# A change to a kernel

A Trainium2 kernel in raw Bass. Each change is traced through the code before it is run; then its result is given, and at the end why.

## The inputs

From the reference program:

~~~python
kernel_name = 'mk_vit_tower_d1_tok_img2048_r4_c12fca'
~~~

The reference program's inputs, by name, type and shape:

~~~text
x: float32 [8, 256, 64, 2]
L0_tok_log_dt: float32 [256]
L0_tok_B_ri: float32 [256, 64, 2]
L0_tok_inv_A_real: float32 [256, 64]
L0_tok_A_imag: float32 [256, 64]
L0_attn_w_in: float32 [2048, 512]
L0_attn_w_param: float32 [2064, 512]
L0_attn_w_out: float32 [512, 1024]
L0_ffn_Wr: float32 [32, 512]
L0_ffn_br: float32 [32]
L0_ffn_W1: float32 [32, 256, 512]
L0_ffn_W2: float32 [32, 512, 256]
L0_ffn_Ws1: float32 [512, 512]
L0_ffn_Ws2: float32 [512, 512]
~~~

## The kernel

This version passes the check below. Parts that the changes do not touch are left out, as marked.

~~~python
import numpy as np
import concourse.bass as bass
from concourse import mybir
from contextlib import ExitStack
F32 = mybir.dt.float32
I32 = mybir.dt.int32
U32 = mybir.dt.uint32
ALU = mybir.AluOpType
ACT = mybir.ActivationFunctionType
AX = mybir.AxisListType
P = 128
NB, NH, D = 8, 256, 512
NT = NB * NH // P
J = 8
HEADS, DS, DH = 16, 64, 64
NCK = 16
KT = D // P
EXP, MH, TOPK, GROUPS, GTOP = 32, 256, 6, 8, 4
GSZ = EXP // GROUPS
SCALE = 2.5
EPS = 1e-5
CAP = NT * P + P
def wait_alone(engine, sem, value, counted):
    engine.wait_ge(sem, value)
    if not isinstance(value, int):
        engine.sem_inc(counted, 1)
class Steps:
    def __init__(self, engine, sem, per_tile=0, counted=None):
        self.engine, self.sem, self.per_tile, self.counted = engine, sem, per_tile, counted
        self.base, self.n = 0, 0
    def start(self, tile):
        self.base, self.n = tile * self.per_tile, 0
    def link(self, instruction, alone=False):
        self.n += 1
        instruction.then_inc(self.sem, 1)
        if alone:
            wait_alone(self.engine, self.sem, self.base + self.n, self.counted)
        else:
            self.engine.wait_ge(self.sem, self.base + self.n)
    def end(self):
        assert self.n == self.per_tile, (self.n, self.per_tile)
def build(nc, t):
    ctx = ExitStack()
    with ctx:
        def sb(name, shape, dt=F32):
            return ctx.enter_context(nc.sbuf_tensor(name, shape, dt))
        def sem(name):
            return ctx.enter_context(nc.semaphore(name))
        w_bx = sb("w_bx", [P, KT, HEADS * P])
        w_c = sb("w_c", [P, KT, HEADS * DS])
        w_r = sb("w_r", [P, KT, HEADS * DH])
        w_dt = sb("w_dt", [P, KT, P])
# ... lines 53 to 57 left out
        ident = sb("ident", [P, P])
        m_gt = sb("m_gt", [P, P])
        m_le = sb("m_le", [P, P])
        m_lt = sb("m_lt", [P, P])
        ones = sb("ones", [P, P])
        diag = sb("diag", [P, J])
        iota = sb("iota", [P, EXP])
# ... lines 65 to 81 left out
        bx = sb("bx", [P, P * HEADS])
        ct = sb("ct", [DS, P * HEADS])
        gt = sb("gt", [P, 8, P])
        rd = sb("rd", [P, NCK, P])
        e0 = sb("e0", [DS, NB, P])
        xp = sb("xp", [P, NCK, DH])
        bd = sb("bd", [P, NB, DS])
        st = sb("st", [DS, NB, DH])
        us = sb("us", [P, KT, P])
        dr = sb("dr", [P, 4, NCK])
# ... lines 92 to 95 left out
        var = sb("var", [P, 2, 2])
        s_rt = sb("s_rt", [P, 3, EXP])
        oh = sb("oh", [P, 2, TOPK, EXP])
        gp = sb("gp", [P, 9, GROUPS])
        gsum = sb("gsum", [P, 4])
        gix = sb("gix", [P, 8], U32)
        top = sb("top", [P, 8])
        tix = sb("tix", [P, 8], U32)
        tixf = sb("tixf", [P, 2, 8])
        msk = sb("msk", [P, EXP])
        macc = sb("macc", [P, EXP])
        posf = sb("posf", [P, 8])
        table = sb("table", [1, 2, P + EXP], I32)
        experts = sb("experts", [1, 2, EXP], I32)
        first_rows = sb("first_rows", [P, 2])
        number = sb("number", [P, 1])
        behind = sb("behind", [P, EXP])
        pick = sb("pick", [P, 4, TOPK], U32)
        gnow = sb("gnow", [P, 4, TOPK])
        slot_now = sb("slot_now", [P, TOPK], U32)
        chosen = sb("chosen", [P, NT, 8])
        place_in = sb("place_in", [P, NT, 8])
        gate = sb("gate", [P, NT, 8])
        bank = [ctx.enter_context(nc.psum_tensor(f"bank{i}", [P, 512], F32)) for i in range(8)]
        lists = nc.dram_tensor("expert_rows", [EXP * CAP, D], F32, kind="Internal").ap()
        results = nc.dram_tensor("expert_results", [NT * P * TOPK + P, D], F32, kind="Internal").ap()
        h3_dram = nc.dram_tensor("h_and_shared", [NT, P, D], F32, kind="Internal").ap()
        s_pre = sem("s4d_inputs_loaded")
        loaded = {n: sem(f"{n}_loaded") for n in ("w_dt", "w_bx", "w_c", "w_r", "w_o", "w_rt", "w_s1", "w_s2", "br")}
        s_cin = sem("c_loaded")
        s_out = sem("out_stored")
        s_h3 = sem("h3_stored")
        s_scat = sem("rows_scattered")
        k_const = sem("constants_ready")
        pool_step = sem("pool_prologue_step")
        dve_pre = sem("dve_prologue_step")
        s_exps = sem("prologue_exps")
        z_ready = sem("z_powers_ready")
        fv_step, fp_step, fa_step = sem("front_dve_step"), sem("front_pool_step"), sem("front_act_step")
        v_ready, w_ready = sem("v_ready"), sem("w_ready")
        hgen_done, hT_ready, htok_done = sem("hgen_done"), sem("hT_ready"), sem("htok_done")
        xn_ready, xnT_done, xnT_ready = sem("xn_ready"), sem("xnT_done"), sem("xnT_ready")
        mv_step, ma_step = sem("main_dve_step"), sem("main_act_step")
        dtraw_done, dtin_ready, sp_ready, dt_ready = (sem(n) for n in ("dtraw_done", "dtin_ready", "sp_ready", "dt_ready"))
        bx_done, bx_copied, c_done, c_copied = (sem(n) for n in ("bx_done", "bx_copied", "c_done", "c_copied"))
        res_done, sigmoid_ready, silu_step, g_ready = (sem(n) for n in ("res_done", "sigmoid_ready", "silu_step", "g_ready"))
        sigma_done, decay_ready, rd_ready = (sem(n) for n in ("sigma_done", "decay_ready", "rd_ready"))
        e0_done, e0_ready, d_done, e_ready, em_ready = (sem(n) for n in ("e0_done", "e0_ready", "d_done", "e_ready", "em_ready"))
        bxtr_done, xp_ready, scores_done, p_ready, cts_ready = (sem(n) for n in ("bxtr_done", "xp_ready", "scores_done", "p_ready", "cts_ready"))
        st_done, st_ready, y_done, yg_ready, out_done, xn2_ready = (sem(n) for n in ("st_done", "st_ready", "y_done", "yg_ready", "out_done", "xn2_ready"))
        tv_step, ta_step = sem("tail_dve_step"), sem("tail_act_step")
        x2T_done, x2T_ready, logits_done, rexp2_ready, lsum_ready = (sem(n) for n in ("x2T_done", "x2T_ready", "logits_done", "router_exp_ready", "logits_ready"))
        up_done, us_ready, down_done, h3_ready = (sem(n) for n in ("up_done", "us_ready", "down_done", "h3_ready"))
        mask_ready, rank_done, slot_ready = (sem(n) for n in ("mask_ready", "rank_done", "slot_ready"))
        out_tiles = [t["out"][c] for c in range(NB)]
        block = ctx.enter_context(nc.Block())
        waited_dve, waited_pool, waited_sp, waited_pe = (sem(f"waited_{e}") for e in ("dve", "pool", "sp", "pe"))
        pre = bx[:, 0:5 * P].rearrange("p (k x) -> p k x", k=5)
        tmp = rd[:, :, :].rearrange("p (a b) i -> p a (b i)", a=16)
        ct_hd = ct[:, :].rearrange("p (t q par) -> p t q par", q=8, par=2)
        ct_ck = ct[:, :].rearrange("p (c hh i) -> p c hh i", c=NB, hh=2)
        bx_hd = bx[:, :].rearrange("p (t h) -> p t h", h=HEADS)
        bx_ck = bx[:, :].rearrange("p (k i) -> p k i", i=P)
        rd_half = rd[:, :, :].rearrange("p (c hh) i -> p c hh i", hh=2)
        WB = 4
        w_exp = [w_bx[:, 0, :], w_bx[:, 1, :]]
        w_exp += [w_o[:, 4 * i:4 * i + 4, :].rearrange("p k d -> p (k d)") for i in range(2)]
        w1 = [w_exp[par][:, 0:KT * MH].rearrange("p (k m) -> p k m", k=KT) for par in range(WB)]
        w2 = [w_exp[par][:, KT * MH:].rearrange("p (k d) -> p k d", k=MH // P) for par in range(WB)]
        x_ring, y_ring = w_bx[:, 2, :], w_bx[:, 3, :]
        xs, xsT, hu = xn[:, :], xT, us[:, 0:2, :]
        CB = 4
        comb = [w[:, :, :].rearrange("p k n -> p (k n)") for w in (w_c, w_r, w_bx[:, 0:2, :], w_bx[:, 2:4, :])]
        zeros_ready, zeros_in = sem("zeros_ready"), sem("zeros_stored")
        counts_done, tiles_ready, sums_done, first_rows_ready, turned, table_ready = (sem(n) for n in (
            "counts_done", "tiles_ready", "sums_done", "first_rows_ready", "rows_turned", "table_ready"))
        tb_step, rings_done = sem("table_step"), sem("rings_done")
        w_first, w_in = sem("first_experts_loaded"), [sem(f"expert_weights_loaded{i}") for i in range(4)]
        x_in, xs_ready, trx_done, xsT_ready = (sem(n) for n in ("x_tile_loaded", "xs_ready", "xs_transposed", "xsT_ready"))
        h_done, relu_step, hu_ready = (sem(n) for n in ("h_done", "relu_step", "hu_ready"))
        y2_done, y_ready, y_out, y_free = (sem(n) for n in ("expert_y_done", "expert_y_ready", "expert_y_stored", "y_slots_freed"))
        gate_ready, pick_step = sem("gates_ready"), sem("pick_step")
        pick_ready, got_h3 = sem("picks_ready"), [sem(f"h3_loaded{i}") for i in range(CB)]
        got = [sem(f"results_gathered{i}") for i in range(CB)]
        comb_step, o_ready = sem("combine_step"), sem("out_tile_ready")
        o_out = [sem(f"out_tile_stored{i}") for i in range(CB)]
        RING = 4
        def expert_of(engine, e):
            return (engine.value_load(experts[0:1, 0, bass.ds(e, 1)], min_val=0, max_val=NT * TOPK + EXP),
                    engine.value_load(experts[0:1, 1, bass.ds(e, 1)], min_val=1, max_val=NT))
        def all_tiles(engine):
            before, own = expert_of(engine, EXP - 1)
            return engine.snap(before + own)
        def list_row(engine, tile):
            return engine.value_load(table[0:1, 0, bass.ds(tile, 1)], min_val=0, max_val=EXP * CAP - P)
        def result_row(engine, tile):
            return engine.value_load(table[0:1, 1, bass.ds(tile, 1)], min_val=0, max_val=NT * P * TOPK)
        def slot_of(tile):
            return bass.ds((tile % RING) * D, D)
        @block.sync
        def _(sp):
            sp.dma_start(pre, t["s4d"]).then_inc(s_pre, 16)
            sp.dma_start(c_in[:, :, :], t["c_tiles"][0]).then_inc(s_cin, 16)
            for dst, name in ((w_dt, "w_dt"), (w_bx, "w_bx"), (w_c, "w_c"), (w_r, "w_r"), (w_o, "w_o"),
                              (w_rt, "w_rt"), (w_s1, "w_s1"), (w_s2, "w_s2")):
                sp.dma_start(dst[:, :, :], t[name]).then_inc(loaded[name], 16)
            sp.dma_start(brow[:, :], t["br"]).then_inc(loaded["br"], 16)
            def load_c(g):
                wait_alone(sp, w_ready, g, waited_sp)
                sp.dma_start(c_in[:, :, :], tile_of(t["c_tiles"], g)).then_inc(s_cin, 16)
            def store_h3(g):
                wait_alone(sp, h3_ready, g + 1, waited_sp)
                sp.dma_start(tile_of(h3_dram, g), h2[:, :]).then_inc(s_h3, 16)
            sp.wait_ge(zeros_ready, 1)
            with sp.Fori(0, EXP) as e:
                sp.dma_start(lists.rearrange("(e r) d -> e r d", e=EXP)[bass.ds(e, 1), 0:P, :].rearrange("o r d -> (o r) d"),
                             x2T[:, :, :].rearrange("p k t -> p (k t)")).then_inc(zeros_in, 16)
            load_c(1)
# ... lines 214 to 231 left out
            def load_x(tile):
                row = list_row(sp, tile)
                wait_alone(sp, xs_ready, tile + 1, waited_sp)
                wait_alone(sp, x_in, 16 * (tile + 1), waited_sp)
                sp.dma_start(x_ring[:, slot_of(tile)], lists[bass.ds(row, P), :]).then_inc(x_in, 16)
            def store_y(tile):
                row = result_row(sp, tile)
                wait_alone(sp, y_ready, tile + 2, waited_sp)
                wait_alone(sp, y_out, 16 * (tile + 1), waited_sp)
                sp.dma_start(results[bass.ds(row, P), :], y_ring[:, slot_of(tile)]).then_inc(y_out, 16)
                sp.sem_inc(y_free, 1)
# ... lines 243 to 252 left out
            def load_h3(g, par):
                sp.dma_start(comb[par][:, 6 * D:7 * D], tile_of(h3_dram, g)).then_inc(got_h3[par], 16)
            def store_out(four, par):
                wait_alone(sp, o_ready, CB * four + par + 1, waited_sp)
                for c in range(NB):
                    sp.dma_start(out_tiles[c][bass.ds((CB * four + par) * 16, 16), :],
                                 comb[par][16 * c:16 * c + 16, 7 * D:8 * D]).then_inc(o_out[par], 16)
# ... lines 260 to 270 left out
        def _(pool):
            step = Steps(pool, pool_step)
            for m in (ident, m_gt, m_le, m_lt, ones):
                pool.memset(m[:, :], 0.0 if m is ident else 1.0)
            pool.memset(diag[:, :], 1.0)
            pool.iota(number[:, :], pattern=[[1, 1]], base=0, channel_multiplier=1,
# ... lines 277 to 281 left out
            pool.affine_select(out=ident[:, :], in_=ident[:, :], compare_op=ALU.not_equal, fill=1.0,
                               base=0, pattern=[[-1, P]], channel_multiplier=1)
            pool.affine_select(out=m_gt[:, :], in_=m_gt[:, :], compare_op=ALU.is_gt, fill=0.0,
                               base=0, pattern=[[-1, P]], channel_multiplier=1)
            pool.affine_select(out=m_le[:, :], in_=m_le[:, :], compare_op=ALU.is_ge, fill=0.0,
# ... lines 287 to 293 left out
            def front(g):
                fs = Steps(pool, fp_step, 7, waited_pool)
                fs.start(g)
                pool.wait_ge(s_cin, (g + 1) * 16)
                if not (isinstance(g, int) and g == 0):
                    wait_alone(pool, hgen_done, g, waited_pool)
                C = lambda i: c_in[:, i, :].rearrange("p (j c) -> p j c", j=J)
                Q = lambda i: q[:, i, bass.ds(g * J, J)].unsqueeze(2).broadcast_to([P, J, NB])
# ... lines 302 to 308 left out
                W = lambda i: w0[:, i, :, :].unsqueeze(3).broadcast_to([P, J, NB, 8])
                Z = lambda i: z64[:, i, bass.ds(g * J, J), :].unsqueeze(2).broadcast_to([P, J, NB, 8])
                T = lambda i: tp[:, i, :].rearrange("p (j c a) -> p j c a", j=J, c=NB)
                for i, (za, zb, op) in enumerate(((0, 1, ALU.subtract), (1, 0, ALU.add))):
                    pool.tensor_tensor(T(0), W(0), Z(za), ALU.mult)
                    fs.link(pool.tensor_tensor(T(1), W(1), Z(zb), ALU.mult))
                    for hh in range(2):
                        lanes = slice(64 * hh, 64 * hh + 64)
                        V = lambda k: tp[lanes, k, :].rearrange("p (j m par) -> p j par m", j=J, par=2)
# ... lines 318 to 323 left out
            def dt_tri(g):
                pool.wait_ge(dt_ready, g + 1)
                if not (isinstance(g, int) and g == 0):
                    pool.wait_ge(y_done, 2 * g)
                pool.tensor_tensor(rd[:, :, :], m_le[:, :].unsqueeze(1).broadcast_to([P, NCK, P]),
                                   dr[:, 3, :].unsqueeze(2).broadcast_to([P, NCK, P]), ALU.mult).then_inc(rd_ready, 1)
            def causal(g):
                for k in range(4):
                    wait_alone(pool, e_ready, 4 * g + k + 1, waited_pool)
                    part = rd[:, 4 * k:4 * k + 4, :]
                    pool.affine_select(out=part, in_=part, compare_op=ALU.is_ge, fill=0.0, base=0,
                                       pattern=[[0, 4], [1, P]], channel_multiplier=-1).then_inc(em_ready, 1)
            def scatter(g):
                wait_alone(pool, slot_ready, g + 1, waited_pool)
                for k in range(TOPK):
                    pool.indirect_dma_start(
                        out=lists, out_offset=bass.IndirectOffsetOnAxis(ap=slot_now[:, k:k + 1], axis=0),
                        in_=xn2[:, :], in_offset=None).then_inc(s_scat, 16)
                pool.wait_ge(s_scat, 16 * TOPK * (g + 1))
            pool.wait_ge(z_ready, 1)
            front(0)
            def iteration(g, first=False, last=False):
                if not last:
                    front(g + 1)
                dt_tri(g)
                causal(g)
                if not first:
                    scatter(g - 1)
            pool.wait_ge(z_ready, 2)
# ... lines 353 to 366 left out
            def gather(four, par):
                wait_alone(pool, pick_ready, CB * four + par + 1, waited_pool)
                for k in range(TOPK):
                    pool.indirect_dma_start(out=comb[par][:, D * k:D * k + D], out_offset=None, in_=results[0:NT * P * TOPK, :],
                                            in_offset=bass.IndirectOffsetOnAxis(ap=pick[:, par, k:k + 1], axis=0)).then_inc(got[par], 16)
# ... lines 372 to 375 left out
        def _(act):
            nc.scalar.preload_act_table_set("natural_log_exp_and_others")
            act.wait_ge(s_pre, 16)
            act.activation(tmp[:, 0, :], pre[:, 0, :], ACT.Exp)
            act.activation(tmp[:, 1, :], pre[:, 2, :], ACT.Exp).then_inc(s_exps, 1)
            def front_h(g):
                act.wait_ge(hgen_done, g + 1)
                src = bank[6][:, :].rearrange("p (j hh c a) -> p j hh c a", j=J, hh=2, c=NB)
                for hh in range(2):
                    for a in range(KT):
                        last = act.activation(xT[:, a, :].rearrange("p (c hh j) -> p hh c j", hh=2, j=J)[:, hh],
                                              src[:, :, hh, :, a].rearrange("p j c -> p c j"), ACT.Copy)
                last.then_inc(hT_ready, 1)
            def front_x(g):
                act.wait_ge(xnT_done, g + 1)
                act.activation(xT[:, :, :], bank[6][:, :].rearrange("p (k t) -> p k t", k=KT), ACT.Copy).then_inc(xnT_ready, 1)
            def copy_bx(g, k):
                act.wait_ge(bx_done, 4 * g + k + 1)
                act.activation(bx_hd[:, :, 4 * k:4 * k + 4], bank[1 + k % 2][:, :].rearrange("p (h t) -> p t h", h=4),
                               ACT.Copy).then_inc(bx_copied, 1)
            def main(g, tail):
                ms = Steps(act, ma_step, 1)
                ms.start(g)
                copy_bx(g, 0)
                act.wait_ge(dtin_ready, g + 1)
                ms.link(act.activation(dr[:, 2, :], dr[:, 1, :], ACT.Exp))
                act.activation(dr[:, 2, :], dr[:, 2, :], ACT.Ln, bias=1.0).then_inc(sp_ready, 1)
                ms.end()
                for k in range(1, 4):
                    copy_bx(g, k)
                for b in range(2):
                    act.wait_ge(c_done, 2 * g + b + 1)
                    for par in range(2):
                        last = act.activation(ct_hd[:, :, 4 * b:4 * b + 4, par],
                                              bank[1 + b][64 * par:64 * par + 64, :].rearrange("p (q t) -> p t q", q=4), ACT.Copy)
                    last.then_inc(c_copied, 1)
                if tail:
                    act.wait_ge(x2T_done, g)
                    act.activation(x2T[:, :, :], bank[3][:, :].rearrange("p (k t) -> p k t", k=KT), ACT.Copy).then_inc(x2T_ready, 1)
                ss = Steps(act, silu_step, 4)
                ss.start(g)
                for b in range(2):
                    act.wait_ge(res_done, 2 * g + b + 1)
                    part = gt[:, 4 * b:4 * b + 4, :]
                    ss.link(act.activation(part, bank[1 + b][:, :].rearrange("p (q t) -> p q t", q=4), ACT.Exp, scale=-1.0))
                    ss.link(act.activation(part, part, ACT.Ln, bias=1.0))
                    act.activation(part, part, ACT.Exp, scale=-1.0).then_inc(sigmoid_ready, 1)
                ss.end()
                if tail:
                    tail_a(g - 1)
                act.wait_ge(sigma_done, g + 1)
                act.activation(dcy[:, :], bank[0][:, 0:NCK], ACT.Exp, scale=-1.0).then_inc(decay_ready, 1)
                act.wait_ge(e0_done, g + 1)
                for b in range(2):
                    last = act.activation(e0[:, 4 * b:4 * b + 4, :], bank[4][DS * b:DS * b + DS, :].rearrange("p (c i) -> p c i", c=4),
                                          ACT.Exp, scale=-1.0)
                last.then_inc(e0_ready, 1)
                for k in range(4):
                    act.wait_ge(d_done, 4 * g + k + 1)
                    act.activation(rd[:, 4 * k:4 * k + 4, :], bank[5 - k % 2][:, :].rearrange("p (c i) -> p c i", c=4),
                                   ACT.Exp, scale=-1.0).then_inc(e_ready, 1)
            def tail_a(g):
                act.wait_ge(lsum_ready, g + 1)
                act.activation(s_rt[:, 1, :], s_rt[:, 0, :], ACT.Exp, scale=-1.0).then_inc(rexp2_ready, 1)
                act.wait_ge(up_done, g + 1)
                ts = Steps(act, ta_step, 1)
                ts.start(g)
                ts.link(act.activation(us[:, :, :], bank[3][:, :].rearrange("p (k t) -> p k t", k=KT), ACT.Relu))
                ts.end()
                act.activation(us[:, :, :], us[:, :, :], ACT.Square).then_inc(us_ready, 1)
            def copy_st(g):
                act.wait_ge(st_done, g + 1)
                for half in range(2):
                    last = act.activation(st[:, :, :].rearrange("p (n half) h -> p half n h", half=2)[:, half],
                                          bank[0][DS * half:DS * half + DS, 0:DH * NB // 2].rearrange("p (n h) -> p n h", h=DH), ACT.Copy)
                last.then_inc(st_ready, 1)
            front_h(0)
            front_x(0)
            def iteration(g, first=False, last=False):
                main(g, not first)
                if not last:
                    front_h(g + 1)
                copy_st(g)
                if not last:
                    front_x(g + 1)
            iteration(0, first=True)
            act.wait_ge(zeros_in, 16 * EXP)
            with act.Fori(1, NT - 1) as g:
                iteration(g)
            iteration(NT - 1, last=True)
            act.wait_ge(x2T_done, NT)
            act.activation(x2T[:, :, :], bank[3][:, :].rearrange("p (k t) -> p k t", k=KT), ACT.Copy).then_inc(x2T_ready, 1)
            tail_a(NT - 1)
            def copy_x(tile):
                act.wait_ge(trx_done, tile + 1)
                act.activation(xsT[:, :, :], bank[2][:, :].rearrange("p (k t) -> p k t", k=KT), ACT.Copy).then_inc(xsT_ready, 1)
# ... lines 472 to 481 left out
        def _(dve):
            step = Steps(dve, dve_pre)
            L = step.link
# ... lines 485 to 487 left out
            T = lambda i: tmp[:, i, :]
# ... lines 489 to 516 left out
            def cmul(link, o, a, b, s, minus=False):
                tt(s[0], a[0], b[0], ALU.mult)
                tt(s[1], a[1], b[1], ALU.mult)
                tt(s[2], a[0], b[1], ALU.mult)
                link(tt(s[3], a[1], b[0], ALU.mult))
                tt(o[0], s[0], s[1], ALU.subtract)
                link(tt(o[1], s[2], s[3], ALU.add))
# ... lines 524 to 558 left out
            def v_gen(g):
                fs = Steps(dve, fv_step, 6)
                fs.start(g)
                for i in range(2):
# ... lines 563 to 596 left out
            def front_ln(g):
                dve.wait_ge(htok_done, g + 1)
                dve.tensor_copy(h_new[:, :], bank[6][:, :]).then_inc(hnew_step, 1)
                dve.wait_ge(hnew_step, g + 1)
                layernorm(g, 0, h_new[:, :], xn[:, :], xn_ready)
            def dt_in(g):
                ms = Steps(dve, mv_step, 2)
                ms.start(g)
                dve.tensor_copy(h_cur[:, :], h_new[:, :])
                dve.wait_ge(dtraw_done, g + 1)
                sc = tv[:, 0:P].rearrange("p (k j) -> p k j", j=J)
                ms.link(tt(sc, bank[0][:, 0:P].rearrange("p (k j) -> p k j", j=J),
                           diag[:, :].unsqueeze(1).broadcast_to([P, NCK, J]), ALU.mult))
                ms.link(dve.tensor_reduce(dr[:, 0, :], sc, AX.X, ALU.add))
                stt(dr[:, 1, :], dr[:, 0, :], -1.0, dr[:, 0, :], ALU.mult, ALU.min).then_inc(dtin_ready, 1)
                ms.end()
            def dt_out(g):
                dve.wait_ge(sp_ready, g + 1)
                stt(dr[:, 3, :], dr[:, 0, :], 0.0, dr[:, 2, :], ALU.max, ALU.add).then_inc(dt_ready, 1)
            def silu(g):
                for b in range(2):
                    dve.wait_ge(sigmoid_ready, 2 * g + b + 1)
                    part = gt[:, 4 * b:4 * b + 4, :]
                    tt(part, part, bank[1 + b][:, :].rearrange("p (q t) -> p q t", q=4), ALU.mult).then_inc(g_ready, 1)
            def chunks(g):
                dve.wait_ge(decay_ready, g + 1)
                def positions(k):
                    dve.wait_ge(bxtr_done, 4 * g + k + 1)
                    src = bank[1 + k % 2][:, :].rearrange("p (c hh x) -> p c hh x", c=2, hh=2)
                    dve.tensor_copy(xp[:, 4 * k:4 * k + 4, :], bank[1 + k % 2][:, :].rearrange("p (c x) -> p c x", c=4)[:, :, DS:P])
                    dec = dcy[:, 4 * k:4 * k + 4].rearrange("p (c hh) -> p c hh", hh=2)[:, :, 0]
                    tt(bd[:, 2 * k:2 * k + 2, :], src[:, :, 0, 0:DS],
                       dec.unsqueeze(2).broadcast_to([P, 2, DS]), ALU.mult).then_inc(xp_ready, 1)
                def decayed(k):
                    dve.wait_ge(scores_done, 4 * g + k + 1)
                    dve.wait_ge(em_ready, 4 * g + k + 1)
                    part = rd[:, 4 * k:4 * k + 4, :]
                    tt(part, part, bank[4 + k % 2][:, :].rearrange("p (c i) -> p c i", c=4), ALU.mult).then_inc(p_ready, 1)
                for half in range(2):
                    for k in range(2):
                        positions(2 * half + k)
                    for k in range(2):
                        decayed(2 * half + k)
                dve.wait_ge(e0_ready, g + 1)
                tt(ct_ck[:, :, 1, :], ct_ck[:, :, 1, :], e0[:, :, :], ALU.mult).then_inc(cts_ready, 1)
            def gate_y(g):
                for b in range(2):
                    dve.wait_ge(y_done, 2 * g + b + 1)
                    part = gt[:, :, 64 * b:64 * b + 64]
                    tt(part, part, bank[1 + b][:, :].rearrange("p (t q) -> p q t", q=8), ALU.mult).then_inc(yg_ready, 1)
            h2_step = sem("h2_step")
            def main_out(g, tail):
                dve.wait_ge(out_done, g + 1)
                if tail:
                    dve.wait_ge(s_h3, 16 * g)
                tt(h2[:, :], h_cur[:, :], bank[7][:, :], ALU.add).then_inc(h2_step, 1)
                dve.wait_ge(h2_step, g + 1)
                if tail:
                    dve.wait_ge(s_scat, 16 * TOPK * g)
                layernorm(g, 1, h2[:, :], xn2[:, :], xn2_ready)
            NS = 21
            def route(g):
                rs_ = Steps(dve, tv_step, NS, waited_dve)
                rs_.start(g)
                K = rs_.link
                s = s_rt[:, 2, :]
                dve.wait_ge(logits_done, g + 1)
                tt(s_rt[:, 0, :], bank[0][:, 0:EXP], brow[:, :], ALU.add).then_inc(lsum_ready, 1)
                dve.wait_ge(rexp2_ready, g + 1)
                K(ts_(s_rt[:, 1, :], s_rt[:, 1, :], 1.0, None, ALU.add))
                K(dve.reciprocal(s, s_rt[:, 1, :]))
                sm = s.rearrange("p (g pr m) -> p g pr m", pr=2, m=2)
                hi = gp[:, 0:2, :].rearrange("p a b -> p (a b)").rearrange("p (g pr) -> p g pr", pr=2)
                lo = gp[:, 2:4, :].rearrange("p a b -> p (a b)").rearrange("p (g pr) -> p g pr", pr=2)
                tt(hi, sm[:, :, :, 0], sm[:, :, :, 1], ALU.max)
                K(tt(lo, sm[:, :, :, 0], sm[:, :, :, 1], ALU.min))
                tt(gp[:, 4, :], hi[:, :, 0], hi[:, :, 1], ALU.max)
                tt(gp[:, 5, :], hi[:, :, 0], hi[:, :, 1], ALU.min)
                K(tt(gp[:, 6, :], lo[:, :, 0], lo[:, :, 1], ALU.max))
                K(tt(gp[:, 5, :], gp[:, 5, :], gp[:, 6, :], ALU.max))
                K(tt(gp[:, 7, :], gp[:, 4, :], gp[:, 5, :], ALU.add), alone=True)
# ... lines 678 to 701 left out
            def place(g):
                rs_ = Steps(dve, rank_step, 3)
                rs_.start(g)
                dve.wait_ge(rank_done, g + 1)
                rs_.link(tt(oh[:, 1, :, :], oh[:, 0, :, :],
                            bank[7][:, 0:EXP].unsqueeze(1).broadcast_to([P, TOPK, EXP]), ALU.mult))
                rs_.link(dve.tensor_reduce(posf[:, 0:TOPK], oh[:, 1, :, :], AX.X, ALU.add))
                rs_.link(stt(slot_now[:, :], tixf[:, 1, 0:TOPK], float(CAP), posf[:, 0:TOPK], ALU.mult, ALU.add))
                rs_.end()
                dve.tensor_copy(chosen[:, bass.ds(g, 1), 0:TOPK].rearrange("p a k -> p (a k)"), tixf[:, 1, 0:TOPK])
                dve.tensor_copy(place_in[:, bass.ds(g, 1), 0:TOPK].rearrange("p a k -> p (a k)"), posf[:, 0:TOPK])
                tt(macc[:, :], macc[:, :], msk[:, :], ALU.add).then_inc(slot_ready, 1)
            def shared(g):
                dve.wait_ge(down_done, g + 1)
                tt(h2[:, :], h2[:, :], bank[3][:, :], ALU.add).then_inc(h3_ready, 1)
# ... lines 717 to 722 left out
            def iteration(g, first=False, last=False):
                dt_in(g)
                if not last:
                    v_gen(g + 1)
                dt_out(g)
                silu(g)
                if not first:
                    route(g - 1)
                chunks(g)
                if not last:
                    front_ln(g + 1)
                if not first:
                    place(g - 1)
                gate_y(g)
                if not first:
                    shared(g - 1)
                main_out(g, not first)
            iteration(0, first=True)
            dve.wait_ge(loaded["br"], 16)
# ... lines 742 to 748 left out
            B = tb.link
# ... lines 750 to 758 left out
            W = lambda k: tv[:, 512 + EXP * k:512 + EXP * (k + 1)]
# ... lines 760 to 777 left out
            def copy_x(tile):
                dve.wait_ge(x_in, 16 * (tile + 2))
                dve.wait_ge(trx_done, tile)
                dve.tensor_copy(xs, x_ring[:, slot_of(tile)]).then_inc(xs_ready, 1)
# ... lines 782 to 789 left out
            def picks(g, par):
                ps = Steps(dve, pick_step, 3)
                ps.start(g)
                now = lambda kept: kept[:, bass.ds(g, 1), 0:TOPK].rearrange("p a k -> p (a k)")
                ps.link(tt(oh[:, 0, :, :], iota[:, :].unsqueeze(1).broadcast_to([P, TOPK, EXP]),
                           now(chosen).unsqueeze(2).broadcast_to([P, TOPK, EXP]), ALU.is_equal))
                ps.link(tt(oh[:, 1, :, :], oh[:, 0, :, :], behind[:, :].unsqueeze(1).broadcast_to([P, TOPK, EXP]), ALU.mult))
                ps.link(dve.tensor_reduce(posf[:, 0:TOPK], oh[:, 1, :, :], AX.X, ALU.add))
                ps.end()
                tt(pick[:, par, :], posf[:, 0:TOPK], now(place_in), ALU.add).then_inc(pick_ready, 1)
                dve.tensor_copy(gnow[:, par, :], gate[:, bass.ds(g, 1), 0:TOPK].rearrange("p a k -> p (a k)")).then_inc(gate_ready, 1)
            def combine(four, par, last=False):
# ... lines 802 to 809 left out
                for k in range(TOPK):
                    ins = stt(o, comb[par][:, D * k:D * k + D], gnow[:, par, k:k + 1],
                              comb[par][:, 6 * D:7 * D] if k == 0 else o, ALU.mult, ALU.add)
                    if k < TOPK - 1:
                        cs.link(ins)
                cs.end()
                ins.then_inc(o_ready, 1)
                if not last:
                    dve.wait_ge(o_ready, g + 1)
                    picks(g + CB, par)
            def wait_out(four, par):
                if isinstance(four, int) and four == 0:
                    return
                dve.wait_ge(o_out[par], 16 * NB * four)
# ... lines 824 to 833 left out
        def _(pe):
            def hgen(g):
                pe.wait_ge(v_ready, g + 1)
                pe.wait_ge(w_ready, g + 1)
                for j in range(J):
                    for par in range(2):
                        for i in range(2):
                            mm = pe.matmul(bank[6][64 * par:64 * par + 64, 64 * j:64 * j + 64], vz[:, i, j, :],
                                           wd[:, i, j, :, par, :], start=(i == 0), stop=(i == 1))
                mm.then_inc(hgen_done, 1)
            def four_transposes(dst, src, done):
                for k in range(KT):
                    mm = pe.transpose(dst[:, P * k:P * k + P], src(k), ident[:, :])
                mm.then_inc(done, 1)
            def tr_h(g):
                pe.wait_ge(hT_ready, g + 1)
                four_transposes(bank[6], lambda k: xT[:, k, :], htok_done)
            def tr_x(g):
                pe.wait_ge(xn_ready, g + 1)
                four_transposes(bank[6], lambda k: xn[:, P * k:P * k + P], xnT_done)
            def project(dst, w, cols, n, done):
                for m in range(n):
                    for k in range(KT):
                        mm = pe.matmul(dst[:, P * m:P * m + P], w[:, k, cols + P * m:cols + P * m + P], xT[:, k, :],
                                       start=(k == 0), stop=(k == KT - 1))
                mm.then_inc(done, 1)
            def projections(g, tail):
                pe.wait_ge(xnT_ready, g + 1)
                if not (isinstance(g, int) and g == 0):
                    pe.wait_ge(st_ready, g)
                first = isinstance(g, int) and g == 0
                if first:
                    pe.wait_ge(loaded["w_dt"], 16)
# ... lines 867 to 869 left out
                for k in range(4):
                    if k < 2:
                        if not (isinstance(g, int) and g == 0):
                            pe.wait_ge(yg_ready, 2 * g - 1 + k)
                    else:
                        pe.wait_ge(bx_copied, 4 * g + k - 1)
                    project(bank[1 + k % 2], w_bx, 512 * k, 4, bx_done)
# ... lines 877 to 881 left out
                if tail:
                    tr_x2(g - 1)
                if first:
                    pe.wait_ge(loaded["w_r"], 16)
                for b in range(2):
                    pe.wait_ge(c_copied, 2 * g + 1 + b)
                    project(bank[1 + b], w_r, 512 * b, 4, res_done)
            def tr_x2(g):
                pe.wait_ge(xn2_ready, g + 1)
                if not (isinstance(g, int) and g == 0):
                    pe.wait_ge(h3_ready, g)
                four_transposes(bank[3], lambda k: xn2[:, P * k:P * k + P], x2T_done)
            def experts_in(g, dtin):
                pe.wait_ge(x2T_ready, g + 1)
                if dtin is not None:
                    pe.wait_ge(dtin_ready, dtin)
                for k in range(KT):
                    mm = pe.matmul(bank[0][:, 0:EXP], x2T[:, k, :], w_rt[:, k, :], start=(k == 0), stop=(k == KT - 1))
                mm.then_inc(logits_done, 1)
                for m in range(KT):
                    for k in range(KT):
                        mm = pe.matmul(bank[3][:, P * m:P * m + P], w_s1[:, k, P * m:P * m + P], x2T[:, k, :],
                                       start=(k == 0), stop=(k == KT - 1))
                mm.then_inc(up_done, 1)
            def decays(g, tail):
                pe.wait_ge(dt_ready, g + 1)
                if tail:
                    pe.wait_ge(lsum_ready, g)
                pe.matmul(bank[0][:, 0:NCK], m_gt[:, :], dr[:, 3, :], start=True, stop=True).then_inc(sigma_done, 1)
                pe.wait_ge(rd_ready, g + 1)
                later = not (isinstance(g, int) and g == 0)
                if later:
                    pe.wait_ge(p_ready, 4 * g - 1)
                for b in range(2):
                    mm = pe.matmul(bank[4][DS * b:DS * b + DS, :], ones[:, 0:DS], rd_half[:, 4 * b:4 * b + 4, 1, :],
                                   start=True, stop=True)
                mm.then_inc(e0_done, 1)
                for k in range(4):
                    if k == 0:
                        if later:
                            pe.wait_ge(p_ready, 4 * g)
                    elif k == 1:
                        pe.wait_ge(e0_ready, g + 1)
                    else:
                        pe.wait_ge(e_ready, 4 * g + k - 1)
                    pe.matmul(bank[5 - k % 2][:, :], m_gt[:, :], rd[:, 4 * k:4 * k + 4, :], start=True, stop=True).then_inc(d_done, 1)
            def scores(g):
                def turn_bx(k):
                    if k < 2:
                        pe.wait_ge(g_ready, 2 * g + 1 + k)
                    else:
                        pe.wait_ge(xp_ready, 4 * g + k - 1)
                    for i in range(4):
                        mm = pe.transpose(bank[1 + k % 2][:, P * i:P * i + P], bx_ck[:, 4 * k + i, :], ident[:, :])
                    mm.then_inc(bxtr_done, 1)
                def score(k):
                    if k < 2:
                        pe.wait_ge(e_ready, 4 * g + 4 - k)
                    else:
                        pe.wait_ge(p_ready, 4 * g + k - 1)
                    for i in range(4):
                        ck = 4 * k + i
                        mm = pe.matmul(bank[4 + k % 2][:, P * i:P * i + P], bx_ck[0:DS, ck, :], ct_ck[:, ck // 2, ck % 2, :],
                                       start=True, stop=True)
                    mm.then_inc(scores_done, 1)
                for half in range(2):
                    for k in range(2):
                        turn_bx(2 * half + k)
                    for k in range(2):
                        score(2 * half + k)
            def experts_out(g):
                experts_out_part(g, 0, 1)
                experts_out_part(g, 1, KT)
            def experts_out_part(g, begin, end):
                if begin == 0:
                    pe.wait_ge(us_ready, g + 1)
                for k in range(begin, end):
                    mm = pe.matmul(bank[3][:, :], us[:, k, :], w_s2[:, k, :], start=(k == 0), stop=(k == KT - 1))
                if end == KT:
                    mm.then_inc(down_done, 1)
            def states(g):
                pe.wait_ge(xp_ready, 4 * g + 4)
                pe.wait_ge(decay_ready, g + 1)
                for c in range(NB):
                    half, n = c % 2, c // 2
                    mm = pe.matmul(bank[0][DS * half:DS * half + DS, DH * n:DH * n + DH], bd[:, c, :], xp[:, 2 * c, :],
                                   start=True, stop=True)
                mm.then_inc(st_done, 1)
            def outputs(g):
                pe.wait_ge(st_ready, g + 1)
                pe.wait_ge(cts_ready, g + 1)
                rd_par = rd[:, :, :].rearrange("p k (j q par) -> p k par j q", q=8, par=2)
                ct_par = ct[:, :].rearrange("p (k j q par) -> p k par j q", j=J, q=8, par=2)
                for b in range(2):
                    pe.wait_ge(p_ready, 4 * g + 2 * b + 2)
                    for n in range(8):
                        ck = 8 * b + n
                        for par in range(2):
                            dst = bank[1 + b][64 * par:64 * par + 64, 64 * n:64 * n + 64]
                            mm = pe.matmul(dst, xp[:, ck, :], rd_par[:, ck, par], start=True, stop=(ck % 2 == 0))
                            if ck % 2:
                                mm = pe.matmul(dst, st[:, ck // 2, :], ct_par[:, ck, par], start=False, stop=True)
                    mm.then_inc(y_done, 1)
            def ranks(g):
                pe.wait_ge(mask_ready, g + 1)
                pe.matmul(bank[7][:, 0:EXP], m_lt[:, :], msk[:, :], start=True, stop=False)
                pe.matmul(bank[7][:, 0:EXP], ones[:, :], macc[:, :], start=False, stop=True).then_inc(rank_done, 1)
            def project_out(g, tail):
                pe.wait_ge(yg_ready, 2 * g + 2)
                if tail:
                    pe.wait_ge(slot_ready, g)
                else:
                    pe.wait_ge(loaded["w_o"], 16)
                for k in range(8):
                    mm = pe.matmul(bank[7][:, :], gt[:, k, :], w_o[:, k, :], start=(k == 0), stop=(k == 7))
                mm.then_inc(out_done, 1)
            pe.wait_ge(k_const, 1)
            hgen(0)
            tr_h(0)
            tr_x(0)
            def iteration(g, first=False, last=False):
                projections(g, not first)
                if not first:
                    experts_in(g - 1, g + 1)
                decays(g, not first)
                if not last:
                    hgen(g + 1)
                scores(g)
                states(g)
                if not last:
                    tr_h(g + 1)
                if not first:
                    ranks(g - 1)
                    experts_out_part(g - 1, 0, 1)
                outputs(g)
                if not first:
                    experts_out_part(g - 1, 1, KT)
                if not last:
                    tr_x(g + 1)
                project_out(g, not first)
            iteration(0, first=True)
            for name in ("w_rt", "w_s1", "w_s2"):
                pe.wait_ge(loaded[name], 16)
            with pe.Fori(1, NT - 1) as g:
                iteration(g)
            iteration(NT - 1, last=True)
            tr_x2(NT - 1)
            pe.wait_ge(st_ready, NT)
            experts_in(NT - 1, None)
            ranks(NT - 1)
            experts_out(NT - 1)
            pe.wait_ge(slot_ready, NT)
            pe.matmul(bank[7][0:EXP, 0:P], macc[:, :], ones[:, :], start=True, stop=True).then_inc(counts_done, 1)
            pe.wait_ge(tiles_ready, 1)
            cnt, ntile = tv[0:EXP, 0:P], tv[0:EXP, P:2 * P]
            for k, (a, b) in enumerate(((ntile, m_lt), (ntile, ident), (cnt, ident), (cnt, m_lt))):
                mm = pe.matmul(bank[5][:, EXP * k:EXP * k + EXP], a, b[0:EXP, 0:EXP], start=True, stop=True)
            mm.then_inc(sums_done, 1)
            pe.wait_ge(first_rows_ready, 1)
            for k in range(2):
                mm = pe.matmul(bank[4][0:1, P * k:P * k + P], first_rows[:, k:k + 1], ident[:, :], start=True, stop=True)
            mm.then_inc(turned, 1)
            def turn_x(tile):
                pe.wait_ge(xs_ready, tile + 1 + RING)
                four_transposes(bank[2], lambda k: xs[:, P * k:P * k + P], trx_done)
            pe.wait_ge(table_ready, 1)
            pe.sem_inc(y_ready, 1)
            turn_x(0)
            pe.wait_ge(w_first, 16 * WB)
            def expert(four, par):
                base, n = expert_of(pe, WB * four + par)
                if not isinstance(four, int):
                    wait_alone(pe, w_in[par], 16 * four, waited_pe)
                with pe.Fori(0, n) as i:
                    tile = pe.snap(base + i)
                    pe.wait_ge(xsT_ready, tile + 1)
                    for m in range(2):
                        for k in range(KT):
                            mm = pe.matmul(bank[m][:, 0:P], w1[par][:, k, P * m:P * m + P], xsT[:, k, :],
                                           start=(k == 0), stop=(k == KT - 1))
# ... lines 1062 to 1073 left out
def tile_of(tiles, g):
    if isinstance(g, int):
        return tiles[g]
    return tiles[bass.ds(g, 1)].rearrange("o a b c -> (o a) b c" if len(tiles.shape) == 4 else "o a b -> (o a) b")
_LAYOUTS = ("s4d", "c_tiles", "w_dt", "w_bx", "w_c", "w_r", "w_o", "w_rt", "w_s1", "w_s2", "br", "experts")
def layouts(x, log_dt, B_ri, inv_A_real, A_imag, w_in, w_param, w_out, Wr, br, W1, W2, Ws1, Ws2):
    def rows(a):
        return a.reshape(NT, 2, J, DS).transpose(1, 3, 0, 2).reshape(P, P)
    def contract(w):
        o, i = w.shape
        return np.ascontiguousarray(w.T.reshape(i // P, P, o).transpose(1, 0, 2))
    s4d = np.stack([rows(inv_A_real), rows(A_imag), rows(np.broadcast_to(log_dt[:, None], (NH, DS))),
                    rows(B_ri[..., 0]), rows(B_ri[..., 1])], axis=1)
    c = x.reshape(NB, NT, 2, J, DS, 2).transpose(1, 2, 4, 5, 3, 0).reshape(NT, P, 2, J * NB)
    wp = w_param.reshape(HEADS, 1 + 2 * DS, D)
    wi = w_in.reshape(2, HEADS, DH, D)
    w_bx = np.concatenate([wp[:, 1:1 + DS], wi[0]], axis=1).reshape(HEADS * P, D)
    d = {
        "s4d": s4d, "c_tiles": c, "w_bx": contract(w_bx), "w_c": contract(wp[:, 1 + DS:].reshape(HEADS * DS, D)),
        "w_r": contract(wi[1].reshape(HEADS * DH, D)),
        "w_dt": contract(np.broadcast_to(wp[None, :, 0], (J, HEADS, D)).reshape(P, D)),
# ... lines 1095 to 1100 left out
def kernel(x, L0_tok_log_dt, L0_tok_B_ri, L0_tok_inv_A_real, L0_tok_A_imag, L0_attn_w_in, L0_attn_w_param,
# ... lines 1102 to 1108 left out
    t = {k: nc.dram_tensor(f"in_{k}", a.shape, F32, kind="ExternalInput").ap() for k, a in arrays.items()}
    t["out"] = nc.dram_tensor("out_0", (NB, NH, D), F32, kind="ExternalOutput").ap()
# ... lines 1111 to 1114 left out
~~~

## The check

Each version is built for the chip and then run in the instruction-level simulator with its race detector on. The run must end, and the outputs must be finite and agree with the reference within bounds. A version can fail by a data race, a semaphore race, a deadlock, NaN or inf, wrong values, a read of memory that it has not written, or a refusal by the build. The simulator fills memory that was never written with NaN and refuses most reads of bytes that still belong to an earlier tile. The race detector takes semaphore waits and drains, with what follows from them, as order. Queue order serves between TensorE's matmuls and transposes, except in the row-tile case below; on another engine it does not order a compute instruction's write after an earlier compute instruction's read, whatever the distance. It also counts as data races, when nothing orders them, two engines on one PSUM bank and 32-partition quadrant, reads included; two matmuls from different row tiles of one tiling mode into one bank and quadrant; and two Pool instructions in which different Q7 cores both read or both write the same 16 partitions, the cores being counted from each operand's start partition. A wait on an engine's compute instruction covers its earlier compute instructions. Most reads of SBUF or PSUM bytes last written under another tensor's name are refused, padding included.

## Change 1, to the kernel above

~~~diff
--- before.py
+++ after.py
@@ -180,6 +180,7 @@
         comb_step, o_ready = sem("combine_step"), sem("out_tile_ready")
         o_out = [sem(f"out_tile_stored{i}") for i in range(CB)]
         RING = 4
+        D_BANK = (5, 5, 4, 5)
         def expert_of(engine, e):
             return (engine.value_load(experts[0:1, 0, bass.ds(e, 1)], min_val=0, max_val=NT * TOPK + EXP),
                     engine.value_load(experts[0:1, 1, bass.ds(e, 1)], min_val=1, max_val=NT))
@@ -425,15 +426,16 @@
                     tail_a(g - 1)
                 act.wait_ge(sigma_done, g + 1)
                 act.activation(dcy[:, :], bank[0][:, 0:NCK], ACT.Exp, scale=-1.0).then_inc(decay_ready, 1)
-                act.wait_ge(e0_done, g + 1)
-                for b in range(2):
-                    last = act.activation(e0[:, 4 * b:4 * b + 4, :], bank[4][DS * b:DS * b + DS, :].rearrange("p (c i) -> p c i", c=4),
-                                          ACT.Exp, scale=-1.0)
-                last.then_inc(e0_ready, 1)
                 for k in range(4):
                     act.wait_ge(d_done, 4 * g + k + 1)
-                    act.activation(rd[:, 4 * k:4 * k + 4, :], bank[5 - k % 2][:, :].rearrange("p (c i) -> p c i", c=4),
+                    act.activation(rd[:, 4 * k:4 * k + 4, :], bank[D_BANK[k]][:, :].rearrange("p (c i) -> p c i", c=4),
                                    ACT.Exp, scale=-1.0).then_inc(e_ready, 1)
+                    if k == 0:
+                        act.wait_ge(e0_done, g + 1)
+                        for b in range(2):
+                            last = act.activation(e0[:, 4 * b:4 * b + 4, :], bank[4][DS * b:DS * b + DS, :].rearrange("p (c i) -> p c i", c=4),
+                                                  ACT.Exp, scale=-1.0)
+                        last.then_inc(e0_ready, 1)
             def tail_a(g):
                 act.wait_ge(lsum_ready, g + 1)
                 act.activation(s_rt[:, 1, :], s_rt[:, 0, :], ACT.Exp, scale=-1.0).then_inc(rexp2_ready, 1)
@@ -909,22 +911,21 @@
                     pe.wait_ge(lsum_ready, g)
                 pe.matmul(bank[0][:, 0:NCK], m_gt[:, :], dr[:, 3, :], start=True, stop=True).then_inc(sigma_done, 1)
                 pe.wait_ge(rd_ready, g + 1)
-                later = not (isinstance(g, int) and g == 0)
-                if later:
-                    pe.wait_ge(p_ready, 4 * g - 1)
+                if not (isinstance(g, int) and g == 0):
+                    pe.wait_ge(p_ready, 4 * g)
+                def between(k):
+                    pe.matmul(bank[D_BANK[k]][:, :], m_gt[:, :], rd[:, 4 * k:4 * k + 4, :], start=True, stop=True).then_inc(d_done, 1)
+                between(0)
                 for b in range(2):
                     mm = pe.matmul(bank[4][DS * b:DS * b + DS, :], ones[:, 0:DS], rd_half[:, 4 * b:4 * b + 4, 1, :],
                                    start=True, stop=True)
                 mm.then_inc(e0_done, 1)
-                for k in range(4):
-                    if k == 0:
-                        if later:
-                            pe.wait_ge(p_ready, 4 * g)
-                    elif k == 1:
-                        pe.wait_ge(e0_ready, g + 1)
-                    else:
-                        pe.wait_ge(e_ready, 4 * g + k - 1)
-                    pe.matmul(bank[5 - k % 2][:, :], m_gt[:, :], rd[:, 4 * k:4 * k + 4, :], start=True, stop=True).then_inc(d_done, 1)
+                pe.wait_ge(e_ready, 4 * g + 1)
+                between(1)
+                pe.wait_ge(e0_ready, g + 1)
+                between(2)
+                pe.wait_ge(e_ready, 4 * g + 2)
+                between(3)
             def scores(g):
                 def turn_bx(k):
                     if k < 2:
@@ -936,7 +937,7 @@
                     mm.then_inc(bxtr_done, 1)
                 def score(k):
                     if k < 2:
-                        pe.wait_ge(e_ready, 4 * g + 4 - k)
+                        pe.wait_ge(e_ready, 4 * g + 3 + k)
                     else:
                         pe.wait_ge(p_ready, 4 * g + k - 1)
                     for i in range(4):
~~~

### Trace

1. The diff, hunk by hunk.
   - `D_BANK = (5, 5, 4, 5)` is a new Python tuple that maps block k to a PSUM bank. The old map `5 - k % 2` gave 5, 4, 5, 4.
   - ScalarE `main`: the wait on `e0_done`, the two `e0` activations from `bank[4]` and the `e0_ready` increment move from before the k loop to after the k=0 activation. The loop reads `bank[D_BANK[k]]` and writes `rd` in place.
   - TensorE `decays`: one wait `p_ready >= 4 * g` replaces the two waits at `4 * g - 1` and `4 * g`. The order becomes `between(0)`, the two e0 matmuls, then `between(1)`, `between(2)` and `between(3)`, with moved waits.
   - TensorE `score`: the wait for k<2 changes from `4 * g + 4 - k` to `4 * g + 3 + k`.

2. Bank map, for a g in the middle. Block 0 uses bank 5, e0 uses bank 4, block 1 uses bank 5, block 2 uses bank 4, block 3 uses bank 5.
   - `between(1)` overwrites bank 5 after `e_ready >= 4g+1`. That increment sits on ScalarE's k=0 activation, which is the reader of bank 5.
   - `between(2)` overwrites bank 4 after `e0_ready >= g+1`. That increment sits on the second of the two e0 activations, and a wait on a compute instruction covers the engine's earlier compute instructions.
   - `between(3)` takes bank 5 after `e_ready >= 4g+2`, the k=1 reader. Every reuse inside `decays` has its wait.

3. Banks 4 and 5 at the entry of `decays`. The last readers from the previous trip are the VectorE `decayed` instructions on `bank[4 + k % 2]`, which raise `p_ready` four times a trip. After trip g-1 it is 4g, so the single wait covers k=2 (bank 4) and k=3 (bank 5). At g=0 the wait is skipped and the banks have no earlier reader in the printed lines. For g=1, `outputs(0)` has already waited for `p_ready >= 4` on the same queue, so this wait adds no cycle.

4. Banks entering `scores`. Score 0 writes bank 4, whose last reader is block 2, signalled at `e_ready = 4g+3`; the new wait is 4g+3. Score 1 writes bank 5, last read by block 3, signalled at 4g+4; the new wait is 4g+4. The reversal matches the new map.

5. Could the new order deadlock? Trip g=0: TensorE issues `between(0)` (`d_done` 1) and e0 (`e0_done` 1), then waits for `e_ready >= 1`. ScalarE needs `d_done >= 1`, writes block 0 (`e_ready` 1), needs `e0_done >= 1`, writes e0 (`e0_ready` 1), then needs `d_done >= 2`. TensorE passes `e_ready >= 1` and issues `between(1)` (`d_done` 2), passes `e0_ready >= 1` and issues `between(2)` (`d_done` 3). ScalarE raises `e_ready` to 2, TensorE issues `between(3)` (`d_done` 4). Pool's `causal` follows `e_ready` and blocks none of these. No cycle; all targets are reached.

6. Operand reads: does moving `between(0)` ahead of e0 change who may touch `rd`? The e0 matmuls read `rd_half[:, 4 * b:4 * b + 4, 1, :]`. With `"p (c hh) i -> p c hh i"` and hh=2, b=0 reads chunks 1, 3, 5, 7 and b=1 reads chunks 9, 11, 13, 15. These should be the products that Pool's `dt_tri` put in `rd`.
   - ScalarE's block k=0 writes `rd[:, 0:4, :]`, that is chunks 0 to 3, in place with Exp. Its only wait since `sigma_done` is `act.wait_ge(d_done, 4 * g + k + 1)`, here `d_done >= 4g+1`.
   - That increment is on `between(0)`, which TensorE now issues before e0. A wait on it covers what precedes it on TensorE, and e0 follows it.
   - The overlap is chunks 1 and 3, read by TensorE (e0, b=0) and written by ScalarE.

7. Is there another line that orders that pair? In `main`, `act.wait_ge(e0_done, g + 1)` now stands inside `if k == 0:` after the activation, so it cannot hold the write back. On TensorE, the e0 matmuls are issued directly after `between(0)`, and nothing there waits for ScalarE to finish; `e_ready >= 4g+1` stands after e0. So neither "e0 read before Exp write" nor the reverse is imposed. In the earlier order e0 came before d block 0 on the TensorE queue, and the `d_done` wait covered it; that cover is gone. The Trainium skill, in its architecture overview, says that engines run in parallel and synchronize only through semaphores, and that unsynchronized access to the same memory is a hazard.

8. Size of the window, and a second party. The matmul for b=0 streams 512 columns from the four chunks, and ScalarE may start as soon as `between(0)` completes. If the Exp result lands first, e0 sums exponentials instead of the triangle of dt, so values may be wrong too. Pool's `causal` k=0 also writes `rd[:, 0:4, :]` after `e_ready >= 4g+1`; that increment likewise does not follow e0, so the pair is unordered as well. The b=1 chunks 9 to 15 are written by ScalarE's blocks 2 and 3, after `e0_done`, and chunks 5 and 7 by block 1, after `e0_done`; these are ordered. Only chunks 1 and 3 are exposed.

9. The `e0` buffer. ScalarE's write at trip g must follow VectorE's read at `cts_ready` of g-1. `outputs(g-1)` on TensorE waits for `cts_ready`, and ScalarE's `e0_done >= g+1` follows it. Ordered.

10. The operands are of the kinds used before: fp32 matmuls into one bank, ScalarE from PSUM to SBUF. No build rule is newly touched. e0's two outputs differ in column tile, not row tile.

11. Weighing. Banks, counts and progress hold. The fault is the ScalarE write of `rd` chunks 0 to 3 against the e0 matmul's read of chunks 1 and 3, present from g=0 on every trip with no ordering wait. The detector looks at order rather than timing, so it should report this first; wrong values would be a later consequence. The forecast is a data race.

Verdict before the run: it fails with a data race (chance of passing: 3 in 100).

### Result

The version failed with a data race.

~~~text
RaceCondition: Single-core race (core 0)
WRITE(rd) without proper synchronization with prior op READ(rd) which is PE instruction #175, but this WRITE is only synchronized with PE instructions through #174.
Prior Instruction I-3116 :  PE Matmult out=[dt.float32@bank4_set:[[512, 64], [1, 512]]] in=[dt.float32@rd_set+128:[[2048, 128], [256, 4], [1, 128]], dt.float32@ones_set:[[128, 128], [1, 64]]] start_tensor_calc=True stop_tensor_calc=True tile_size=(128, 64) tile_position=(0, 0) 
Current Instruction I-1141 : ACT Activation wait:S[d_done]>=1 out=[dt.float32@rd_set:[[2048, 128], [1, 512]]] in=[dt.float32@bank5_set:[[512, 128], [1, 512]], 0, -1, 0] func=ActivationFunctionType.Exp  update:S[e_ready]++1
~~~

## Trying a fix

Steps 6 and 7 found it: PE #175 is the b=0 e0 matmul (`rd` offset 128, chunk 1), #174 is `between(0)`, and the Exp over `rd` elements 0 to 511 waits only `d_done`>=1. It needs `e0_done` first; moving that wait up keeps the new matmul order.

~~~diff
--- before.py
+++ after.py
@@ -427,4 +427,5 @@
                 act.wait_ge(sigma_done, g + 1)
                 act.activation(dcy[:, :], bank[0][:, 0:NCK], ACT.Exp, scale=-1.0).then_inc(decay_ready, 1)
+                act.wait_ge(e0_done, g + 1)
                 for k in range(4):
                     act.wait_ge(d_done, 4 * g + k + 1)
@@ -432,5 +433,4 @@
                                    ACT.Exp, scale=-1.0).then_inc(e_ready, 1)
                     if k == 0:
-                        act.wait_ge(e0_done, g + 1)
                         for b in range(2):
                             last = act.activation(e0[:, 4 * b:4 * b + 4, :], bank[4][DS * b:DS * b + DS, :].rearrange("p (c i) -> p c i", c=4),
~~~

`e0_done` sits on the second e0 matmul, so both reads of `rd` precede every Exp write of the trip; `causal` inherits that order through `e_ready`. TensorE issues `between(0)` and e0 without waiting for this trip's ScalarE `rd` blocks, so the earlier wait closes no cycle. The bank waits, the counts and the Exp-before-e0 order on ScalarE stay. The remaining risk is a second fault hidden behind the first, and the recounted bank reuses show none. Chance of passing: 93 in 100.

The patched version passed the check.

The run confirms that `e0_done` ahead of the k loop closes the reported pair and that no second fault shows in the simulator; the patched version was not run on a chip. The patch cures the fault. ScalarE's block-0 Exp can no longer overlap the `e0` matmuls, and it also waits for b=1, which does not read its chunks. The TensorE order and `D_BANK` stay; the `d_done` wait at k=0 is now redundant, though its increment still counts.

## Why change 1 failed

The deciding rule comes from the check: a wait on an engine's compute instruction covers its earlier compute instructions, never its successors. Before the change two things protected the read: ScalarE waited for `e0_done` ahead of the loop, and `e0` stood before every `d_done` increment on TensorE. The change removed both. A chip has no order here either, since nothing but a semaphore orders the two engines; exponentials could then enter the `e0` sum.

The trace in hindsight. Steps 6 and 7 decided it and hold. Step 8's second pair, Pool's `causal` on `rd[:, 0:4, :]`, was also unordered, though the message does not name it. In the patched version `causal` waits for `e_ready`, which now follows ScalarE's `e0_done` wait, so that pair is ordered too. The failing run stopped at the first race and left the bank map, counts and progress of steps 2 to 5 open. The patched version keeps the bank map, the TensorE waits and the counts, and its pass agrees with those steps.

To carry over. When an instruction that raises a semaphore is moved ahead of another on the same queue, list the reads and writes that the semaphore's wait used to cover. Check each for a conflicting access behind that wait, here the Exp into `rd` after `d_done`, and see whether another wait still orders the two.
